# A change to a kernel

A Trainium2 kernel in raw Bass. Each change is traced through the code before it is run; then its result is given, and at the end why.

## The inputs

The reference program's inputs, by name, type and shape:

~~~text
L0_attn_x: float32 [1, 2048, 128]
L0_attn_wq: float32 [128, 128]
L0_attn_wk: float32 [128, 128]
L0_attn_wv: float32 [128, 128]
L0_attn_wo: float32 [128, 128]
L0_attn_w1: float32 [128, 352]
L0_attn_w2: float32 [352, 128]
L0_attn_w3: float32 [128, 352]
L0_attn_ln1_g: float32 [128]
L0_attn_ln1_b: float32 [128]
L0_attn_ln2_g: float32 [128]
L0_attn_ln2_b: float32 [128]
L0_ffn_gate_W: float32 [128, 8]
L0_ffn_mlp_W1: float32 [4, 128, 512]
L0_ffn_mlp_b1: float32 [4, 512]
L0_ffn_mlp_W2: float32 [4, 512, 128]
L0_ffn_mlp_b2: float32 [4, 128]
L0_ffn_kan_ln_g0: float32 [4, 128]
L0_ffn_kan_ln_b0: float32 [4, 128]
L0_ffn_kan_sl_W0: float32 [4, 1024, 256]
L0_ffn_kan_sl_b0: float32 [4, 256]
L0_ffn_kan_ln_g1: float32 [4, 256]
L0_ffn_kan_ln_b1: float32 [4, 256]
L0_ffn_kan_sl_W1: float32 [4, 2048, 128]
L0_ffn_kan_sl_b1: float32 [4, 128]
~~~

## The kernel

This version passes the check below. Parts that the changes do not touch are left out, as marked.

~~~python
from contextlib import ExitStack
import numpy as np
import concourse.bass as bass
from concourse import mybir
ALU = mybir.AluOpType
ACT = mybir.ActivationFunctionType
AX = mybir.AxisListType
F32 = mybir.dt.float32
BF16 = mybir.dt.bfloat16
F16 = mybir.dt.float16
I32 = mybir.dt.int32
U32 = mybir.dt.uint32
P = 128
T = 2048
NT = T // P
C = 128
NE = 8
E2 = NE // 2
TOPK = 2
# ... lines 20 to 25 left out
EPS = 1e-5
MAXB = TOPK * T // P + NE - 1
NS = MAXB + 7
# ... lines 29 to 35 left out
def bc(ap, axis, n):
    a = ap.unsqueeze(axis)
    shape = list(a.shape)
    shape[axis] = n
    return a.to_broadcast(shape)
def constants(nc, k):
    sb, sem = k.sb, k.sem
# ... lines 43 to 45 left out
    k.earlier = sb("earlier", [P, NE, NE])
# ... lines 47 to 52 left out
    k.scan_ones = sb("scan_ones", [P, NT])
# ... lines 54 to 56 left out
def make_constants(pool, k):
# ... lines 58 to 62 left out
    pool.memset(k.scan_ones[:], 1.0).then_inc(k.const_made, 1)
# ... lines 64 to 78 left out
    sb = k.sb
# ... lines 80 to 97 left out
    sb = lambda name, shape: ctx.enter_context(nc.sbuf_tensor(f"{name}_{n}", shape, F32))
# ... lines 99 to 122 left out
def route(nc, k, a, n):
    with ExitStack() as ctx:
        sb = lambda name, shape, dt=F32: ctx.enter_context(nc.sbuf_tensor(f"{name}_{n}", shape, dt))
        ps = lambda name, shape: ctx.enter_context(nc.psum_tensor(f"{name}_{n}", shape, F32))
        sem = lambda name: k.phase_sem(f"{name}_{n}")
        xn = sb("xn", [P, NT, C])
        xnT = sb("xnT", [P, NT * P])
# ... lines 130 to 142 stand in the diff
        prob = sb("prob", [P, NT, NE])
        above = sb("above", [P, NT, NE, NE])
        equal = sb("equal", [P, NT, NE, NE])
        place = sb("place", [P, NT, NE])
        chosen = sb("chosen", [P, NT, NE])
        pick = sb("pick", [P, TOPK, NT, NE])
# ... lines 149 to 158 left out
        at = sb("at", [P, TOPK, NT])
# ... lines 160 to 176 left out
        tab = sb("tab", [P, 2, NS])
        xT_ps = [ps(f"xT_ps{i}", [P, 4 * P]) for i in range(2)]
        logit_ps = ps("logit_ps", [P, NT, NE])
        cum_ps = ps("cum_ps", [P, NT, NE])
        sum_ps = ps("sum_ps", [P, NT, NE])
        found_ps = ps("found_ps", [P, 2, NS])
        var_ready, rstd_ready, xn_ready = sem("var_ready"), sem("rstd_ready"), sem("xn_ready")
# ... lines 184 to 190 stand in the diff
        with nc.Block() as block:
            @block.vector
            def _(dve):
                done = [0]
                def link(ins):
                    done[0] += 1
                    ins.then_inc(step, 1)
                    dve.wait_ge(step, done[0])
                if n == 0:
                    dve.wait_ge(k.x_loaded, 16)
                for t in range(NT):
                    last = nc.vector.bn_stats(st[:, t], k.xs[:, t])
                link(last)
                for t in range(NT):
                    last = nc.vector.bn_aggr(mv[:, t], st[:, t])
# ... lines 206 to 226 stand in the diff
                nc.vector.tensor_tensor(above[:], bc(logit[:], 2, NE), bc(logit[:], 3, NE), ALU.is_gt)
                link(nc.vector.tensor_tensor(equal[:], bc(logit[:], 2, NE), bc(logit[:], 3, NE),
                                             ALU.is_equal))
                nc.vector.tensor_tensor(below[:], logit[:], bc(top[:], 2, NE),
                                        ALU.subtract).then_inc(below_ready, 1)
                dve.wait_ge(k.const_made, k.N_CONST)
                link(nc.vector.tensor_tensor(equal[:], equal[:], bc(k.earlier[:], 1, NT), ALU.mult))
                link(nc.vector.tensor_tensor(above[:], above[:], equal[:], ALU.add))
                link(nc.vector.tensor_reduce(place[:], above[:], AX.X, ALU.add))
# ... lines 236 to 239 left out
                nc.vector.tensor_reduce(is_kan[:], pick[:, :, :, E2:NE], AX.X, ALU.add)
                dve.wait_ge(counts_ready, 1)
                link(nc.vector.tensor_copy(tile_sum[:], sum_ps[:]))
                for e in range(NE):
                    last = nc.vector.tensor_tensor_scan(up_to[:, :, e], k.scan_ones[:], tile_sum[:, :, e],
# ... lines 245 to 274 left out
                for j in range(TOPK):
                    nc.vector.tensor_tensor(in_row[:, j * NT:(j + 1) * NT], bc(row_f[:, j], 2, P),
                                            bc(k.lane_no[:], 1, NT), ALU.is_equal).then_inc(numbers_ready, 1)
# ... lines 278 to 315 left out
                if n == 0:
                    for e in range(E2):
                        dve.wait_ge(summed, e + 1)
                        sums = xT_ps[e % 2]
                        nc.vector.tensor_tensor(k.kan_b0[:, e], k.kan_b0[:, e], sums[:, 0:F2],
                                                ALU.add).then_inc(sum_added, 1)
                        nc.vector.tensor_tensor(k.kan_b1[:, e], k.kan_b1[:, e], sums[:, F2:F2 + C],
                                                ALU.add).then_inc(sum_added, 1)
            @block.sync
            def _(sp):
                if n == 0:
                    sp.dma_start(k.xs[:], a.x[0].rearrange("(t p) c -> p t c", p=P)).then_inc(k.x_loaded, 16)
# ... lines 328 to 330 left out
                rows = k.x_rows.rearrange("(h t p) c -> h p t c", h=2, p=P)
                sp.wait_ge(xn_ready, NT)
                sp.dma_start(rows[0], xn[:]).then_inc(k.rows_in_dram[n], 16)
                load_kan(sp, k, a, n, 1)
                sp.wait_ge(xh_ready, NT)
                sp.dma_start(rows[1], xh[:]).then_inc(k.rows_in_dram[n], 16)
# ... lines 337 to 340 left out
            def _(pool):
# ... lines 342 to 344 left out
                pool.wait_ge(var_ready, 1)
                nc.gpsimd.tensor_tensor(rstd[:], var_eps[:], k.minus_half[:], ALU.pow).then_inc(rstd_ready, 1)
                pool.wait_ge(var_ready, 2)
                nc.gpsimd.tensor_tensor(rstd2[:], var_eps2[:], k.minus_half[:], ALU.pow).then_inc(rstd_ready, 1)
            @block.tensor
            def _(pe):
                pe.wait_ge(k.const_made, k.N_CONST)
                for g in range(NT // 4):
                    if g >= 2:
                        pe.wait_ge(xT_copied, g - 1)
                    for t in range(4 * g, 4 * g + 4):
                        pe.wait_ge(xn_ready, t + 1)
# ... lines 357 to 376 left out
                if n == 0:
                    for e in range(E2):
# ... lines 379 to 385 left out
                        for c in range(F2C):
                            for g in range(G):
                                last = nc.tensor.matmul(sums[:, F2:F2 + C], k.ones[:], k.kan_w1[:, e, c, g],
                                                        start=(c == 0 and g == 0), stop=(c == F2C - 1 and g == G - 1))
                        last.then_inc(summed, 1)
            @block.scalar
            def _(act):
# ... lines 393 to 402 stand in the diff
    return nc.values_load_multi_w_load_instructions(
        row, engines=[eng.engine], min_val=0, max_val=E2 - 1,
        skip_runtime_bounds_check_because="the table counts the experts that end before a block, E2 - 1 at most")[1]
def mlp_blocks(nc, k, a, n):
    with ExitStack() as ctx:
        sb = lambda name, shape, dt=F32: ctx.enter_context(nc.sbuf_tensor(f"{name}_{n}", shape, dt))
        ps = lambda name, shape: ctx.enter_context(nc.psum_tensor(f"{name}_{n}", shape, F32))
        sem = lambda name: k.phase_sem(f"{name}_{n}")
        x_in = [sb(f"m_x_in{u}", [P, C]) for u in range(2)]
# ... lines 412 to 414 left out
        y = [sb(f"m_y{u}", [P, C]) for u in range(2)]
# ... lines 416 to 420 left out
        loaded, stored = ([sem(f"m_{x}{u}") for u in range(2)] for x in ("loaded", "stored"))
# ... lines 422 to 425 left out
        def pairs(eng):
# ... lines 427 to 429 left out
        with nc.Block() as block:
            @block.gpsimd
            def _(pool):
                end = pairs(pool)
                def gather(u, rows):
                    pool.indirect_dma_start(
                        x_in[u][:], None, k.x_rows,
                        bass.IndirectOffsetOnAxis(ap=rows.bitcast(U32), axis=0)).then_inc(loaded[u], 16)
# ... lines 438 to 459 left out
                for u in range(2):
                    pool.wait_ge(loaded[u], end * 16 + 16)
# ... lines 462 to 464 left out
            def _(pe):
                end = pairs(pe)
                def turn(u, nth):
                    pe.wait_ge(loaded[u], nth * 16)
# ... lines 469 to 496 left out
            def _(dve):
# ... lines 498 to 501 left out
                with dve.Fori(0, end) as ii:
                    e_pair = experts(dve, ii)
                    for u in range(2):
# ... lines 505 to 507 left out
                        nc.vector.tensor_tensor(z[:], z_ps[:], k.mlp_b1[:, bass.ds(e, 1)],
                                                ALU.add).then_inc(z_ready, 1)
# ... lines 510 to 513 left out
                        nc.vector.tensor_tensor(y[u][:], y_ps[:], k.mlp_b2[:, bass.ds(e_last, 1)],
                                                ALU.add).then_inc(y_ready, 1)
# ... lines 516 to 525 left out
def kan_blocks(nc, k, a, n):
    with ExitStack() as ctx:
        sb = lambda name, shape, dt=F32: ctx.enter_context(nc.sbuf_tensor(f"{name}_{n}", shape, dt))
        ps = lambda name, shape: ctx.enter_context(nc.psum_tensor(f"{name}_{n}", shape, F32))
        sem = lambda name: k.phase_sem(f"{name}_{n}")
# ... lines 531 to 535 left out
        st = sb("k_st", [P, 6])
        mv = sb("k_mv", [P, 2])
        var_eps = sb("k_var_eps", [P, 1])
        rstd = sb("k_rstd", [P, 1])
# ... lines 540 to 549 left out
        loaded, stored = ([sem(f"k_{x}{u}") for u in range(2)] for x in ("loaded", "stored"))
# ... lines 551 to 553 left out
        z_done, z_ready, stats_done, var_ready = sem("k_z_done"), sem("k_z_ready"), sem("k_stats_done"), sem("k_var_ready")
        mean_ready, rstd_ready, zn_ready = sem("k_mean_ready"), sem("k_rstd_ready"), sem("k_zn_ready")
# ... lines 556 to 560 left out
        def pairs(eng):
# ... lines 562 to 564 left out
        with nc.Block() as block:
            @block.gpsimd
            def _(pool):
# ... lines 568 to 572 left out
                def gather(u):
# ... lines 574 to 576 left out
                    ).then_inc(loaded[u], 16)
                def one_round(i, ii, u, first):
# ... lines 579 to 587 left out
                    pool.wait_ge(var_ready, i + 1)
                    nc.gpsimd.tensor_tensor(rstd[:], var_eps[:], k.minus_half[:, 0:1],
                                            ALU.pow).then_inc(rstd_ready, 1)
# ... lines 591 to 605 left out
                for u in range(2):
                    pool.wait_ge(loaded[u], end * 16 + 16)
# ... lines 608 to 610 left out
            def _(pe):
                end = pairs(pe)
                def turn(u, nth):
                    pe.wait_ge(loaded[u], nth * 16)
# ... lines 615 to 651 left out
            def _(dve):
                end = pairs(dve)
                def affine0(e, blocks_turned):
                    dve.wait_ge(turned, blocks_turned)
                    nc.vector.tensor_scalar(h0T[:], xT_ps[:], k.kan_g0[:, bass.ds(e, 1)],
                                            k.kan_c0[:, bass.ds(e, 1)], ALU.mult, ALU.add).then_inc(h0_ready, 1)
                def square0(before):
                    for h in range(H0):
                        dve.wait_ge(tanh0_done, before + h + 1)
                        part = slice(h * G0, (h + 1) * G0)
                        nc.vector.tensor_tensor(basis0[:, part], tanh0[:, part], tanh0[:, part],
                                                ALU.mult).then_inc(basis0_ready, 1)
# ... lines 664 to 666 left out
                with dve.Fori(0, end) as ii:
                    e_pair = experts(dve, ii)
                    for u in range(2):
# ... lines 670 to 673 left out
                        for h in range(H1):
                            dve.wait_ge(tanh1_done, H1 * i + h + 1)
                            part = slice(h * G1, (h + 1) * G1)
                            nc.vector.tensor_tensor(basis1[:, part], tanh1[:, part], tanh1[:, part],
                                                    ALU.mult).then_inc(basis1_ready, 1)
                        dve.wait_ge(z_done, i + 1)
                        nc.vector.tensor_tensor(z[:], k.kan_b0[:, bass.ds(e, 1)], z_ps[:],
                                                ALU.subtract).then_inc(z_ready, 1)
                        dve.wait_ge(z_ready, i + 1)
                        nc.vector.bn_stats(st[:], z[:]).then_inc(stats_done, 1)
                        dve.wait_ge(h0_ready, 1)
                        dve.wait_ge(stats_done, i + 1)
                        nc.vector.bn_aggr(mv[:], st[:]).then_inc(mean_ready, 1)
                        dve.wait_ge(mean_ready, i + 1)
                        nc.vector.tensor_scalar(var_eps[:], mv[:, 1:2], EPS, None, ALU.add).then_inc(var_ready, 1)
                        square0(H0 * i + H0)
                        dve.wait_ge(rstd_ready, i + 1)
                        nc.vector.tensor_scalar(zn[:], z[:], mv[:, 0:1], rstd[:], ALU.subtract,
                                                ALU.mult).then_inc(zn_ready, 1)
# ... lines 693 to 700 left out
                        nc.vector.tensor_tensor(y[u][:], k.kan_b1[:, bass.ds(e_last, 1)], y_ps[:],
                                                ALU.subtract).then_inc(y_ready, 1)
            @block.scalar
            def _(act):
                end = pairs(act)
                def tanh0_parts():
                    for g in range(G):
                        ins = nc.scalar.activation(tanh0[:, g], h0T[:], ACT.Tanh, bias=float(-0.5 * GRID[g]),
                                                   scale=0.5)
# ... lines 710 to 713 left out
                with act.Fori(0, end) as ii:
                    for u in range(2):
                        i = 2 * ii + u
                        act.wait_ge(h1_ready, i + 1)
                        for g in range(G):
                            ins = nc.scalar.activation(tanh1[:, g], h1T[:], ACT.Tanh, bias=float(-0.5 * GRID[g]),
                                                       scale=0.5)
# ... lines 721 to 725 left out
def combine(nc, k, a, n, out):
    PART = 4
    with ExitStack() as ctx:
        got = ctx.enter_context(nc.sbuf_tensor(f"got_{n}", [P, TOPK, NT, C], F32))
        loaded = [k.phase_sem(f"got_loaded{g}_{n}") for g in range(NT // PART)]
        first_added, x_ready = (k.phase_sem(f"{x}_{n}") for x in ("first_added", "x_ready"))
        rows = k.y_rows[0:TOPK * T].rearrange("(j t p) c -> p j t c", j=TOPK, p=P)
        parts = [slice(g * PART, (g + 1) * PART) for g in range(NT // PART)]
        with nc.Block() as block:
            @block.scalar
            def _(act):
                for g, part in enumerate(parts):
                    act.dma_start(got[:, 1, part], rows[:, 1, part]).then_inc(loaded[g], 16)
            @block.vector
            def _(dve):
                for g in range(NT // PART):
                    dve.wait_ge(loaded[g], 16 * TOPK)
# ... lines 743 to 751 left out
            def _(sp):
                for g, part in enumerate(parts):
                    sp.dma_start(got[:, 0, part], rows[:, 0, part]).then_inc(loaded[g], 16)
                if out is not None:
                    tiles = out[0].rearrange("(t p) c -> p t c", p=P)
                    for g, part in enumerate(parts):
                        sp.wait_ge(x_ready, g + 1)
                        sp.dma_start(tiles[:, part], k.xs[:, part]).then_inc(k.stored_out, 16)
# ... lines 760 to 767 left out
NH = 16
HD = C // NH
PAIRS = NH // 2
WINDOW = 128
assert WINDOW == P
PARTS = 3
RUNS = [(0, 3), (3, 2), (5, 1)]
N_PROD = 6
M_ROW = N_PROD * HD
NEG = -1e30
VW = PARTS * HD + 2
HID = 352
HIDC = [(0, 128), (128, 128), (256, 96)]
QK_G = 4
def layernorm_stats(dve, link, x, st, mv, var_eps, ready):
    for t in range(NT):
        last = dve.bn_stats(st[:, t], x[:, t])
    link(last)
    for t in range(NT):
        last = dve.bn_aggr(mv[:, t], st[:, t])
    link(last)
    dve.tensor_scalar(var_eps[:], mv[:, :, 1], EPS, None, ALU.add).then_inc(ready, 1)
def project(nc, k, a, s):
    with ExitStack() as ctx:
        sb = lambda name, shape, dt=F32: ctx.enter_context(nc.sbuf_tensor(f"a_{name}", shape, dt))
        ps = lambda name, shape: ctx.enter_context(nc.psum_tensor(f"a_{name}", shape, F32))
        sem = lambda name: k.phase_sem(f"a_{name}")
        W4 = 4 * P
# ... lines 796 to 810 stand in the diff
        rest = sb("rest", [P, W4])
        vrest = sb("vrest", [P, W4])
        vrest2 = sb("vrest2", [P, W4])
        nT_ps = ps("nT_ps", [P, W4])
        q_ps = [[ps(f"q_ps{x}{y}", [P, W4]) for y in range(2)] for x in range(2)]
        v_ps = ps("v_ps", [P, 4, C])
        loaded, w_swapped, var_ready, rstd_ready = sem("loaded"), sem("w_swapped"), sem("var_ready"), sem("rstd_ready")
# ... lines 818 to 829 stand in the diff
                sp.dma_start(w[:, 0], a.wq).then_inc(loaded, 16)
# ... lines 831 to 864 stand in the diff
                pool.wait_ge(s.mask_set, 1)
                pool.affine_select(out=s.mask[:], in_=s.mask[:], compare_op=ALU.is_ge, fill=NEG, base=0,
                                   pattern=[[0, 2], [1, 2 * P]], channel_multiplier=-1).then_inc(s.mask_set, 1)
# ... lines 868 to 885 stand in the diff
                def link(ins):
                    done[0] += 1
# ... lines 888 to 910 stand in the diff
                    dve.wait_ge(v_done, g + 1)
                    v = v_ps[:].rearrange("p t (h d) -> p t h d", h=NH)
                    link(nc.vector.tensor_copy(dst[:, :, :, 0:HD], v))
                    nc.vector.tensor_tensor(by_head(vrest[:]), v, dst[:, :, :, 0:HD], ALU.subtract).then_inc(v_used, 1)
                    dve.wait_ge(v_used, g + 1)
                    link(nc.vector.tensor_copy(dst[:, :, :, HD:2 * HD], by_head(vrest[:])))
                    link(nc.vector.tensor_tensor(dst[:, :, :, 2 * HD:3 * HD], by_head(vrest[:]),
                                                 dst[:, :, :, HD:2 * HD], ALU.subtract))
                for u in range(NU):
                    x, g = u % 2, u // 2
                    cols = slice(g * W4, (g + 1) * W4)
                    dve.wait_ge(qk_done, u + 1)
                    if u >= 1:
                        dve.wait_ge(hi_ready, u)
                    nc.vector.tensor_tensor(by_cos[:], q_ps[x][0][:], cos[:, cols], ALU.mult)
                    nc.vector.tensor_tensor(by_sin[:], q_ps[x][1][:], sin[:, cols], ALU.mult).then_inc(qk_used, 1)
                    dve.wait_ge(qk_used, u + 1)
# ... lines 928 to 937 stand in the diff
                def chunk_T(g):
# ... lines 939 to 956 stand in the diff
                    if g:
                        pe.wait_ge(nT_ready, g)
                    for t in range(4):
                        pe.wait_ge(n1_ready, 4 * g + t + 1)
# ... lines 961 to 967 stand in the diff
                        if g + 1 < NCH:
                            chunk_T(g + 1)
                        pe.wait_ge(nT_ready, g + 1)
                        if g:
                            pe.wait_ge(v_used, g)
                        for t in range(4):
                            last = nc.tensor.matmul(v_ps[:, t], n1T[:, (4 * g + t) * P:(4 * g + t + 1) * P], w[:, 2],
                                                    start=True, stop=True)
# ... lines 976 to 983 stand in the diff
        sb = lambda name, shape, dt=F32: ctx.enter_context(nc.sbuf_tensor(f"x_{name}", shape, dt))
        sem = lambda name: k.phase_sem(f"x_{name}")
        minus_max = sb("minus_max", [P, NT, NH])
        mT = sb("mT", [NH, T])
        mrest = sb("mrest", [NH, T])
        mpart = sb("mpart", [NH, PARTS, T], BF16)
        NG = NH // QK_G
# ... lines 991 to 994 left out
        m_dram = nc.dram_tensor("m_parts", [PARTS, NH, T], BF16, kind="Internal").ap()
        with ExitStack() as psctx:
            sc_ps = [psctx.enter_context(nc.psum_tensor(f"x_sc_ps{g}", [P, QK_G, 2 * P], F32)) for g in range(NG)]
            with nc.Block() as block:
# ... lines 999 to 1021 left out
                def _(dve):
                    def reduce(i, first):
                        for g in range(NG):
                            dve.wait_ge(scored, i * NG + g + 1)
                            src = sc_ps[g][:, :, P:] if first else sc_ps[g][:]
                            dst = minus_max[:, bass.ds(i, 1), g * QK_G:(g + 1) * QK_G]
                            nc.vector.tensor_reduce(dst, src, AX.X, ALU.max, negate=True).then_inc(reduced, 1)
# ... lines 1029 to 1032 left out
        with nc.Block() as block:
# ... lines 1034 to 1041 left out
            def _(dve):
# ... lines 1043 to 1049 left out
                nc.vector.tensor_tensor(mrest[:], mT[:], mpart[:, 0], ALU.subtract).then_inc(rest1, 1)
# ... lines 1051 to 1053 left out
                nc.vector.tensor_tensor(mpart[:, 2], mrest[:], mpart[:, 1], ALU.subtract).then_inc(low, 1)
            @block.sync
            def _(sp):
# ... lines 1057 to 1059 left out
                for odd in range(2):
                    row = 64 * odd + M_ROW
                    sp.dma_start(s.q_stack[row:row + PARTS, :, 0:T],
                                 m_dram.rearrange("r (p two) t -> two r p t", two=2)[odd]).then_inc(in_done, 16)
                sp.wait_ge(in_done, 32)
def attend(nc, k, a, s):
    with ExitStack() as ctx:
        sb = lambda name, shape, dt=F32: ctx.enter_context(nc.sbuf_tensor(f"p_{name}", shape, dt))
        ps = lambda name, shape: ctx.enter_context(nc.psum_tensor(f"p_{name}", shape, F32))
        sem = lambda name: k.phase_sem(f"p_{name}")
# ... lines 1070 to 1092 left out
        with nc.Block() as block:
# ... lines 1094 to 1131 left out
            def _(act):
# ... lines 1133 to 1141 left out
                def round_off(j, u, g, first):
# ... lines 1143 to 1145 left out
                    nc.scalar.copy(hi[u][:, head_slice(g)], prob[g][:]).then_inc(hi_act, 1)
# ... lines 1147 to 1156 left out
            def _(pool):
                def one_round(j, u, first, second):
                    pool.wait_ge(hi_act, j * 2 + 1)
                    nc.gpsimd.tensor_tensor(low[u][:, head_slice(0)], prob[0][:], hi[u][:, head_slice(0)],
                                            ALU.subtract).then_inc(low_pool, 1)
# ... lines 1162 to 1200 left out
def finish_attention(nc, k, a, s):
    with ExitStack() as ctx:
        sb = lambda name, shape, dt=F32: ctx.enter_context(nc.sbuf_tensor(f"f_{name}", shape, dt))
        ps = lambda name, shape: ctx.enter_context(nc.psum_tensor(f"f_{name}", shape, F32))
        sem = lambda name: k.phase_sem(f"f_{name}")
        W4 = 4 * P
        NCH = NT // 4
        attT = sb("attT", [P, W4])
        st = sb("st", [P, NT, 6])
        mv = sb("mv", [P, NT, 2])
        var_eps = sb("var_eps", [P, NT])
        rstd = sb("rstd", [P, NT])
# ... lines 1213 to 1221 left out
        var_ready, rstd_ready, n2_ready = sem("var_ready"), sem("rstd_ready"), sem("n2_ready")
# ... lines 1223 to 1226 left out
        with nc.Block() as block:
            @block.tensor
            def _(pe):
# ... lines 1230 to 1242 left out
                pe.wait_ge(h_ready, NCH)
# ... lines 1244 to 1265 left out
            def _(act):
                for g in range(NCH):
# ... lines 1268 to 1270 left out
                    nc.scalar.copy(attT[:], T_ps[:]).then_inc(aT_ready, 1)
                for g in range(NCH):
                    act.wait_ge(nT_done, g + 1)
                    nc.scalar.activation(n2T[:], T_ps[:], ACT.Identity, bias=k.ln_vec[:, 3:4],
                                         scale=k.ln_vec[:, 2:3]).then_inc(nT_ready, 1)
# ... lines 1276 to 1282 left out
            def _(pool):
                pool.wait_ge(var_ready, 1)
                nc.gpsimd.tensor_tensor(rstd[:], var_eps[:], k.minus_half[:], ALU.pow).then_inc(rstd_ready, 1)
            @block.vector
            def _(dve):
                done = [0]
                def link(ins):
                    done[0] += 1
                    ins.then_inc(step, 1)
                    dve.wait_ge(step, done[0])
                for g in range(NCH):
                    dve.wait_ge(wo_done, g + 1)
                    part = slice(4 * g, 4 * g + 4)
                    last = nc.vector.tensor_tensor(s.res[:, part], s.res[:, part], w_ps[:], ALU.add)
                    last.then_inc(h_ready, 1)
                dve.wait_ge(h_ready, NCH)
                layernorm_stats(nc.vector, link, s.res, st, mv, var_eps, var_ready)
                link(nc.vector.tensor_tensor(k.xs[:], k.xs[:], s.res[:], ALU.add))
                dve.wait_ge(rstd_ready, 1)
                for g in range(NCH):
# ... lines 1303 to 1308 left out
                    for c, (at, size) in enumerate(HIDC):
# ... lines 1310 to 1312 left out
                        nc.vector.tensor_tensor(hid[0:size, c], gate[0:size, c], u3_ps[(3 * g + c) % 2][0:size],
                                                ALU.mult).then_inc(hid_ready, 1)
                    dve.wait_ge(y_done, g + 1)
                    part = slice(4 * g, 4 * g + 4)
                    nc.vector.tensor_tensor(k.xs[:, part], k.xs[:, part], w_ps[:], ALU.add).then_inc(x_ready, 1)
def attention(nc, k, a):
    with ExitStack() as ctx:
        sb = lambda name, shape, dt=F32: ctx.enter_context(nc.sbuf_tensor(f"s_{name}", shape, dt))
        s = Names()
        s.res = sb("res", [P, NT, C])
# ... lines 1323 to 1354 left out
def macaron(nc, a, out):
    with ExitStack() as ctx:
        k = Names()
        k.sb = lambda name, shape, dt=F32: ctx.enter_context(nc.sbuf_tensor(name, shape, dt))
        k.sem = lambda name: ctx.enter_context(nc.semaphore(name))
        k.x_rows = nc.dram_tensor("x_rows", [2 * T, C], F32, kind="Internal").ap()
        k.y_rows = nc.dram_tensor("y_rows", [ROWS_OUT, C], F32, kind="Internal").ap()
        k.xs = k.sb("xs", [P, NT, C])
# ... lines 1363 to 1377 left out
def kernel(**inputs):
# ... lines 1379 to 1381 left out
    arrays, a = {}, Names()
    for name in _INS:
        data = np.ascontiguousarray(inputs[name])
        arrays[f"in_{name}_dram"] = data
        handle = nc.dram_tensor(f"in_{name}_dram", data.shape, mybir.dt.from_np(data.dtype), kind="ExternalInput")
        a.__dict__[name.removeprefix("L0_attn_").removeprefix("L0_ffn_")] = handle.ap()
    by_channel = [np.asarray(inputs[f"L0_ffn_kan_ln_{v}"]).reshape(E2, -1, P).transpose(2, 1, 0)
                  for v in ("g0", "b0", "g1", "b1")]
    arrays["in_kan_ln_dram"] = np.ascontiguousarray(np.concatenate(by_channel, axis=1))
    a.kan_ln = nc.dram_tensor("in_kan_ln_dram", arrays["in_kan_ln_dram"].shape, F32, kind="ExternalInput").ap()
    arrays["in_attn_ln_dram"] = np.ascontiguousarray(np.stack(
        [np.asarray(inputs[f"L0_attn_{v}"]) for v in ("ln1_g", "ln1_b", "ln2_g", "ln2_b")], axis=1))
    a.attn_ln = nc.dram_tensor("in_attn_ln_dram", (C, 4), F32, kind="ExternalInput").ap()
    freqs = 1.0 / np.float32(10000.0) ** (np.arange(0, HD, 2, dtype=np.float32) / np.float32(HD))
# ... lines 1396 to 1403 stand in the diff
    return r.results[0]["out_0_dram"]
~~~

## The check

Each version is built for the chip and then run in the instruction-level simulator with its race detector on. The run must end, and the outputs must be finite and agree with the reference within bounds. A version can fail by a data race, a semaphore race, a deadlock, NaN or inf, wrong values, a read of memory that it has not written, or a refusal by the build. The simulator fills memory that was never written with NaN and refuses most reads of bytes that still belong to an earlier tile.

## Change 1, to the kernel above

~~~diff
--- before.py
+++ after.py
@@ -130,13 +130,11 @@
         xh = sb("xh", [P, NT, C])
         st = sb("st", [P, NT, 6])
         mv = sb("mv", [P, NT, 2])
-        st2 = sb("st2", [P, NT, 6])
-        mv2 = sb("mv2", [P, NT, 2])
         var_eps = sb("var_eps", [P, NT])
         var_eps2 = sb("var_eps2", [P, NT])
         rstd = sb("rstd", [P, NT])
         rstd2 = sb("rstd2", [P, NT])
-        shift2 = sb("shift2", [P, NT])
+        rstd_sq = sb("rstd_sq", [P, NT])
         logit = sb("logit", [P, NT, NE])
         top = sb("top", [P, NT])
         below = sb("below", [P, NT, NE])
@@ -184,7 +182,7 @@
         xT_ready, xT_copied = sem("xT_ready"), sem("xT_copied")
         logits_ready, below_ready, prob_ready = sem("logits_ready"), sem("below_ready"), sem("prob_ready")
         chosen_ready, counts_ready = sem("chosen_ready"), sem("counts_ready")
-        shift2_ready, xh_ready = sem("shift2_ready"), sem("xh_ready")
+        xh_ready = sem("xh_ready")
         numbers_ready, found_ready = sem("numbers_ready"), sem("found_ready")
         summed, sum_added = sem("summed"), sem("sum_added")
         step = sem("step")
@@ -206,21 +204,13 @@
                 link(last)
                 nc.vector.tensor_scalar(var_eps[:], mv[:, :, 1], EPS, None, ALU.add).then_inc(var_ready, 1)
                 dve.wait_ge(rstd_ready, 1)
+                link(nc.vector.tensor_tensor(rstd_sq[:], rstd[:], rstd[:], ALU.mult))
+                link(nc.vector.tensor_tensor(var_eps2[:], mv[:, :, 1], rstd_sq[:], ALU.mult))
+                nc.vector.tensor_scalar(var_eps2[:], var_eps2[:], EPS, None, ALU.add).then_inc(var_ready, 1)
                 for t in range(NT):
                     last = nc.vector.tensor_scalar(xn[:, t], k.xs[:, t], mv[:, t, 0:1], rstd[:, t:t + 1],
                                                    ALU.subtract, ALU.mult)
                     last.then_inc(xn_ready, 1)
-                dve.wait_ge(xn_ready, NT)
-                for t in range(NT):
-                    last = nc.vector.bn_stats(st2[:, t], xn[:, t])
-                link(last)
-                for t in range(NT):
-                    last = nc.vector.bn_aggr(mv2[:, t], st2[:, t])
-                link(last)
-                nc.vector.tensor_scalar(var_eps2[:], mv2[:, :, 1], EPS, None, ALU.add).then_inc(var_ready, 1)
-                dve.wait_ge(rstd_ready, 2)
-                nc.vector.scalar_tensor_tensor(shift2[:], mv2[:, :, 0], -1.0, rstd2[:],
-                                               ALU.mult, ALU.mult).then_inc(shift2_ready, 1)
                 dve.wait_ge(logits_ready, 1)
                 link(nc.vector.tensor_copy(logit[:], logit_ps[:]))
                 nc.vector.tensor_reduce(top[:], logit[:], AX.X, ALU.max)
@@ -393,10 +383,9 @@
                 for g in range(NT // 4):
                     act.wait_ge(xT_ready, g + 1)
                     nc.scalar.copy(xnT[:, g * 4 * P:(g + 1) * 4 * P], xT_ps[g % 2][:]).then_inc(xT_copied, 1)
-                act.wait_ge(shift2_ready, 1)
+                act.wait_ge(rstd_ready, 2)
                 for t in range(NT):
-                    nc.scalar.activation(xh[:, t], xn[:, t], ACT.Identity, bias=shift2[:, t:t + 1],
-                                         scale=rstd2[:, t:t + 1]).then_inc(xh_ready, 1)
+                    nc.scalar.activation(xh[:, t], xn[:, t], ACT.Copy, scale=rstd2[:, t:t + 1]).then_inc(xh_ready, 1)
                 act.wait_ge(below_ready, 1)
                 nc.scalar.activation(prob[:], below[:], ACT.Exp).then_inc(prob_ready, 1)
 def load_experts(nc, eng, row):
@@ -796,15 +785,17 @@
         NCH = NT // 4
         n1 = sb("n1", [P, NT, C])
         n1T = sb("n1T", [P, T])
-        w = sb("w", [P, 5, C])
+        w = sb("w", [P, 3, C])
+        wp = sb("wp", [P, 4, C])
         cos = sb("cos", [P, T])
         sin = sb("sin", [P, T])
         st = sb("st", [P, NT, 6])
         mv = sb("mv", [P, NT, 2])
-        mv2 = sb("mv2", [P, NT, 2])
+        rstd_sq = sb("rstd_sq", [P, NT])
+        scale = sb("scale", [P, NT])
         var_eps = sb("var_eps", [P, NT])
         rstd = sb("rstd", [P, 2, NT])
-        part = sb("part", [P, 2, PARTS, W4], BF16)
+        part = sb("part", [P, 2, PARTS, 2 * W4], BF16)
         by_cos = sb("by_cos", [P, W4])
         by_sin = sb("by_sin", [P, W4])
         turned_ = sb("turned", [P, W4])
@@ -818,12 +809,17 @@
         n1_ready, nT_done, nT_ready = sem("n1_ready"), sem("nT_done"), sem("nT_ready")
         qk_done, qk_used, v_done, v_used = sem("qk_done"), sem("qk_used"), sem("v_done"), sem("v_used")
         rot_ready, hi_ready, rest_ready, mid_ready = sem("rot_ready"), sem("hi_ready"), sem("rest_ready"), sem("mid_ready")
-        parts_ready, parts_out, k_cleared, q_cleared = sem("parts_ready"), sem("parts_out"), sem("k_cleared"), sem("q_cleared")
+        parts_ready, k_cleared, q_cleared = sem("parts_ready"), sem("k_cleared"), sem("q_cleared")
+        parts_out = [sem(f"parts_out{x}") for x in range(2)]
+        v_set, k_ones = sem("v_set"), sem("k_ones")
         stacked = sem("stacked")
         v_hi, v_rest, v_mid, v_rest2, v_split = sem("v_hi"), sem("v_rest"), sem("v_mid"), sem("v_rest2"), sem("v_split")
         step = sem("step")
-        parts_dram = nc.dram_tensor("qk_parts", [2, PARTS, C, T], BF16, kind="Internal").ap()
+        stack_dram = nc.dram_tensor("qk_stack", [2, 2, N_PROD, HD * PAIRS, T], BF16, kind="Internal").ap()
+        N_RUNS = len(RUNS)
         NU = 2 * NCH
+        def key_rows(r0, r1, odd):
+            return s.k_stack[r0:r1].bitcast(F32).rearrange("r (p two) t -> r two p t", two=2)[:, odd]
         with nc.Block() as block:
             @block.sync
             def _(sp):
@@ -831,34 +827,36 @@
                 sp.dma_start(w[:, 1], a.wk).then_inc(loaded, 16)
                 sp.dma_start(w[:, 2], a.wv).then_inc(loaded, 16)
                 sp.dma_start(k.ln_vec[:], a.attn_ln).then_inc(loaded, 16)
-                for tab, src in ((cos, a.cos), (sin, a.sin)):
-                    for h in range(NH):
-                        sp.dma_start(tab[h * HD:(h + 1) * HD], src).then_inc(loaded, 16)
+                sp.dma_start(cos[:], a.cos).then_inc(loaded, 16)
+                sp.dma_start(sin[:], a.sin).then_inc(loaded, 16)
                 sp.dma_start(s.wo[:], a.wo).then_inc(s.tail_loaded, 16)
                 sp.dma_start(s.w1[:], a.w1).then_inc(s.tail_loaded, 16)
                 sp.dma_start(s.w3[:], a.w3).then_inc(s.tail_loaded, 16)
                 for c, (at, size) in enumerate(HIDC):
                     sp.dma_start(s.w2[0:size, c], a.w2[at:at + size]).then_inc(s.tail_loaded, 16)
-                sp.wait_ge(k_cleared, 4)
-                sp.wait_ge(q_cleared, 1)
-                for u in range(NU):
-                    x, g = u % 2, u // 2
-                    sp.wait_ge(parts_ready, u + 1)
-                    cols = slice(g * W4, (g + 1) * W4)
-                    sp.dma_start(parts_dram[x, :, :, cols].rearrange("r c t -> c r t"), part[:, x]).then_inc(parts_out, 16)
-                    sp.wait_ge(parts_out, 16 * u + 16)
-                    for odd in range(2):
-                        for r, (c0, cn) in enumerate(RUNS):
-                            for c in range(cn):
-                                row = 64 * odd + (c0 + c) * HD
-                                src = parts_dram[x, c if x == 0 else r, :, cols].rearrange(
-                                    "(p two d) t -> two d p t", two=2, d=HD)[odd]
-                                if x == 0:
-                                    dst = s.q_stack[row:row + HD, :, cols]
-                                else:
-                                    dst = s.k_stack[row:row + HD, odd::2, cols]
-                                sp.dma_start(dst, src).then_inc(stacked, 16)
-                sp.wait_ge(stacked, 16 * NU * 2 * N_PROD)
+                for h in range(NCH // 2):
+                    cols = slice(2 * h * W4, 2 * (h + 1) * W4)
+                    for x, stack in enumerate((s.q_stack, s.k_stack)):
+                        sp.wait_ge(parts_ready, 2 * (2 * h + 1) + x + 1)
+                        for odd in range(2):
+                            rows = slice(64 * odd, 64 * (odd + 1))
+                            for run, (c0, cn) in enumerate(RUNS):
+                                src = part[rows, x, 0:cn] if x == 0 else bc(part[rows, x, run], 1, cn)
+                                sp.dma_start(stack_dram[x, odd, c0:c0 + cn, :, cols].rearrange("c k t -> k c t"),
+                                             src).then_inc(parts_out[x], 16)
+                        sp.wait_ge(parts_out[x], 16 * 2 * N_RUNS * (h + 1))
+                        if h == 0:
+                            if x == 0:
+                                sp.wait_ge(q_cleared, 1)
+                            else:
+                                sp.wait_ge(k_cleared, 2)
+                                sp.wait_ge(k_ones, 2)
+                        for odd in range(2):
+                            rows = slice(64 * odd, 64 * odd + M_ROW)
+                            dst = stack[rows, :, cols] if x == 0 else stack[rows, odd::2, cols]
+                            sp.dma_start(dst, stack_dram[x, odd, :, :, cols].rearrange(
+                                "c (d p) t -> (c d) p t", d=HD)).then_inc(stacked, 16)
+                sp.wait_ge(stacked, 16 * NCH * 2)
             @block.gpsimd
             def _(pool):
                 pool.memset(s.mask[:], 0.0).then_inc(s.mask_set, 1)
@@ -868,18 +866,16 @@
                 pool.wait_ge(s.mask_set, 2)
                 pool.affine_select(out=s.mask[:], in_=s.mask[:], compare_op=ALU.is_ge, fill=NEG, base=WINDOW,
                                    pattern=[[0, 2], [-1, 2 * P]], channel_multiplier=1).then_inc(s.mask_set, 1)
+                pool.memset(s.q_stack[:].bitcast(F32), 0.0).then_inc(q_cleared, 1)
                 pool.wait_ge(var_ready, 1)
                 nc.gpsimd.tensor_tensor(rstd[:, 0], var_eps[:], k.minus_half[:], ALU.pow).then_inc(rstd_ready, 1)
                 pool.wait_ge(var_ready, 2)
                 nc.gpsimd.tensor_tensor(rstd[:, 1], var_eps[:], k.minus_half[:], ALU.pow).then_inc(rstd_ready, 1)
                 ones2 = float(np.array([0x3F803F80], np.uint32).view(np.float32)[0])
-                words = s.k_stack[:].bitcast(F32).rearrange("r (p two) t -> r two p t", two=2)
-                pool.memset(s.q_stack[:].bitcast(F32), 0.0).then_inc(q_cleared, 1)
-                pool.wait_ge(q_cleared, 1)
-                for m, (r0, r1, odd, value) in enumerate(((32, 64, 0, ones2), (64, 128, 0, 0.0),
-                                                          (96, 128, 1, ones2), (0, 64, 1, 0.0))):
-                    pool.memset(words[r0:r1, odd], value).then_inc(k_cleared, 1)
-                    pool.wait_ge(k_cleared, m + 1)
+                pool.wait_ge(rstd_ready, 2)
+                pool.memset(key_rows(32, 64, 0), ones2).then_inc(k_ones, 1)
+                pool.wait_ge(k_ones, 1)
+                pool.memset(key_rows(96, 128, 1), ones2).then_inc(k_ones, 1)
             @block.vector
             def _(dve):
                 done = [0]
@@ -888,23 +884,29 @@
                     ins.then_inc(step, 1)
                     dve.wait_ge(step, done[0])
                 nc.vector.tensor_copy(s.ident16[:], k.ident[:]).then_inc(s.ident16_ready, 1)
-                nc.vector.memset(s.v_parts[:], 1.0)
                 layernorm_stats(nc.vector, link, k.xs, st, mv, var_eps, var_ready)
                 dve.wait_ge(rstd_ready, 1)
+                link(nc.vector.tensor_tensor(rstd_sq[:], rstd[:, 0], rstd[:, 0], ALU.mult))
+                link(nc.vector.tensor_tensor(var_eps[:], mv[:, :, 1], rstd_sq[:], ALU.mult))
+                nc.vector.tensor_scalar(var_eps[:], var_eps[:], EPS, None, ALU.add).then_inc(var_ready, 1)
                 for t in range(NT):
-                    last = nc.vector.tensor_scalar(s.res[:, t], k.xs[:, t], mv[:, t, 0:1], rstd[:, 0, t:t + 1],
-                                                   ALU.subtract, ALU.mult)
-                link(last)
-                layernorm_stats(nc.vector, link, s.res, st, mv2, var_eps, var_ready)
+                    nc.vector.tensor_scalar(s.res[:, t], k.xs[:, t], mv[:, t, 0:1], rstd[:, 0, t:t + 1],
+                                            ALU.subtract, ALU.mult)
                 dve.wait_ge(rstd_ready, 2)
+                link(nc.vector.tensor_tensor(scale[:], rstd[:, 0], rstd[:, 1], ALU.mult))
                 for t in range(NT):
-                    nc.vector.tensor_scalar(n1[:, t], s.res[:, t], mv2[:, t, 0:1], rstd[:, 1, t:t + 1],
+                    nc.vector.tensor_scalar(n1[:, t], k.xs[:, t], mv[:, t, 0:1], scale[:, t:t + 1],
                                             ALU.subtract, ALU.mult).then_inc(n1_ready, 1)
-                dve.wait_ge(loaded, 16 * (4 + 2 * NH))
+                dve.wait_ge(loaded, 16 * 6)
                 link(nc.vector.tensor_scalar(w[:, 0], w[:, 0], float(HD) ** -0.5, None, ALU.mult))
-                pairs = w[:].rearrange("p m (c two) -> p m c two", two=2)
-                nc.vector.tensor_copy(pairs[:, 3:5, :, 0], pairs[:, 0:2, :, 1])
-                nc.vector.tensor_copy(pairs[:, 3:5, :, 1], pairs[:, 0:2, :, 0]).then_inc(w_swapped, 1)
+                for x in range(2):
+                    src = w[:, x].rearrange("r (p o e f) -> r o e f p", p=PAIRS, o=2, f=2)
+                    same = wp[:, x].rearrange("r (o e f p) -> r o e f p", p=PAIRS, o=2, f=2)
+                    swapped = wp[:, 2 + x].rearrange("r (o e f p) -> r o e f p", p=PAIRS, o=2, f=2)
+                    for f in range(2):
+                        nc.vector.tensor_copy(same[:, :, :, f], src[:, :, :, f]).then_inc(w_swapped, 1)
+                        nc.vector.tensor_copy(swapped[:, :, :, f], src[:, :, :, 1 - f]).then_inc(w_swapped, 1)
+                dve.wait_ge(v_set, 1)
                 def values(g):
                     dst = s.v_parts[:, g * 4 + 1:(g + 1) * 4 + 1]
                     by_head = lambda x: x.rearrange("p (t h d) -> p t h d", t=4, h=NH)
@@ -928,10 +930,12 @@
                     nc.vector.tensor_tensor(turned_[:], by_cos[:], by_sin[:], ALU.add).then_inc(rot_ready, 1)
                     if x == 0:
                         values(g)
+                    half = slice((g % 2) * W4, (g % 2 + 1) * W4)
                     dve.wait_ge(hi_ready, u + 1)
-                    nc.vector.tensor_tensor(rest[:], turned_[:], part[:, x, 0], ALU.subtract).then_inc(rest_ready, 1)
+                    nc.vector.tensor_tensor(rest[:], turned_[:], part[:, x, 0, half],
+                                            ALU.subtract).then_inc(rest_ready, 1)
                     dve.wait_ge(mid_ready, u + 1)
-                    nc.vector.tensor_tensor(part[:, x, 2], rest[:], part[:, x, 1],
+                    nc.vector.tensor_tensor(part[:, x, 2, half], rest[:], part[:, x, 1, half],
                                             ALU.subtract).then_inc(parts_ready, 1)
             @block.scalar
             def _(act):
@@ -939,18 +943,25 @@
                     act.wait_ge(nT_done, g + 1)
                     nc.scalar.activation(n1T[:, g * W4:(g + 1) * W4], nT_ps[:], ACT.Identity,
                                          bias=k.ln_vec[:, 1:2], scale=k.ln_vec[:, 0:1]).then_inc(nT_ready, 1)
-                act.wait_ge(loaded, 16 * (4 + 2 * NH))
+                nc.scalar.copy(s.v_parts[:].rearrange("p t h d -> p (t h d)"),
+                               k.scan_ones[:, 0:1].to_broadcast([P, (NT + 1) * NH * VW])).then_inc(v_set, 1)
+                for r0, r1, odd in ((64, 128, 0), (0, 64, 1)):
+                    nc.scalar.activation(key_rows(r0, r1, odd),
+                                         bc(bc(k.scan_ones[r0:r1, 0], 1, T // 2), 1, PAIRS),
+                                         ACT.Copy, scale=0.0).then_inc(k_cleared, 1)
+                act.wait_ge(loaded, 16 * 6)
                 chunk_T(0)
                 for u in range(NU):
                     x, g = u % 2, u // 2
                     if x == 0 and g + 1 < NCH:
                         chunk_T(g + 1)
                     act.wait_ge(rot_ready, u + 1)
-                    if u >= 2:
-                        act.wait_ge(parts_out, 16 * (u - 1))
-                    nc.scalar.copy(part[:, x, 0], turned_[:]).then_inc(hi_ready, 1)
+                    half = slice((g % 2) * W4, (g % 2 + 1) * W4)
+                    if g % 2 == 0 and g:
+                        act.wait_ge(parts_out[x], 16 * 2 * N_RUNS * (g // 2))
+                    nc.scalar.copy(part[:, x, 0, half], turned_[:]).then_inc(hi_ready, 1)
                     act.wait_ge(rest_ready, u + 1)
-                    nc.scalar.copy(part[:, x, 1], rest[:]).then_inc(mid_ready, 1)
+                    nc.scalar.copy(part[:, x, 1, half], rest[:]).then_inc(mid_ready, 1)
             @block.tensor
             def _(pe):
                 def chunk_T(g):
@@ -961,7 +972,7 @@
                         last = nc.tensor.transpose(nT_ps[:, t * P:(t + 1) * P], n1[:, 4 * g + t], k.ident[:])
                     last.then_inc(nT_done, 1)
                 chunk_T(0)
-                pe.wait_ge(w_swapped, 1)
+                pe.wait_ge(w_swapped, 8)
                 for u in range(NU):
                     x, g = u % 2, u // 2
                     if x == 0:
@@ -976,8 +987,8 @@
                         last.then_inc(v_done, 1)
                     if u >= 2:
                         pe.wait_ge(qk_used, u - 1)
-                    nc.tensor.matmul(q_ps[x][0][:], w[:, x], n1T[:, g * W4:(g + 1) * W4], start=True, stop=True)
-                    nc.tensor.matmul(q_ps[x][1][:], w[:, 3 + x], n1T[:, g * W4:(g + 1) * W4], start=True,
+                    nc.tensor.matmul(q_ps[x][0][:], wp[:, x], n1T[:, g * W4:(g + 1) * W4], start=True, stop=True)
+                    nc.tensor.matmul(q_ps[x][1][:], wp[:, 2 + x], n1T[:, g * W4:(g + 1) * W4], start=True,
                                      stop=True).then_inc(qk_done, 1)
 def maxima(nc, k, a, s):
     with ExitStack() as ctx:
@@ -1396,8 +1407,9 @@
     angle = np.outer(np.arange(T, dtype=np.float32), freqs.astype(np.float32)).astype(np.float64).T
     cos, sin = np.cos(angle), np.sin(angle)
     for name, table in (("cos", np.stack([cos, cos], 1)), ("sin", np.stack([-sin, sin], 1))):
-        arrays[f"in_{name}_dram"] = np.ascontiguousarray(table.reshape(HD, T).astype(np.float32))
-        a.__dict__[name] = nc.dram_tensor(f"in_{name}_dram", (HD, T), F32, kind="ExternalInput").ap()
+        by_channel = table.reshape(HD, T).astype(np.float32)
+        arrays[f"in_{name}_dram"] = np.ascontiguousarray(np.tile(np.repeat(by_channel, PAIRS, axis=0), (2, 1)))
+        a.__dict__[name] = nc.dram_tensor(f"in_{name}_dram", (C, T), F32, kind="ExternalInput").ap()
     out = nc.dram_tensor("out_0_dram", (1, T, C), F32, kind="ExternalOutput").ap()
     macaron(nc, a, out)
     r = run_bass_kernel_spmd(nc, [arrays], core_ids=[0])
~~~

### Trace

1. Hunks, in order.
 - route buffers: `st2`, `mv2`, `shift2` go; `rstd_sq` [P,16] is added.
 - route semaphores: `shift2_ready` goes.
 - route vector: `var_eps2` is now var·rstd² + EPS; the second bn pass and its waits on `xn_ready` and `rstd_ready` 2 go.
 - route scalar: waits `rstd_ready` 2; `xh` becomes a Copy scaled by `rstd2`.
 - project buffers: `w` [P,3,C], `wp` [P,4,C], `rstd_sq`, `scale`, and `part` twice as wide; `mv2` goes.
 - project semaphores: `parts_out` becomes two, `v_set` and `k_ones` are new; `stack_dram` replaces `parts_dram`; `key_rows` is new.
 - project sync: two full table loads, and stacking in halves through DRAM.
 - project gpsimd: `q_stack` memset earlier; zeroing of `k_stack` leaves for scalar.
 - project vector: analytic second norm, permuted weights, `v_set` wait, `half` slices.
 - project scalar: fills `v_parts`, zeroes `k_stack` parts, `half` slices.
 - project tensor: `w_swapped` 8, operands from `wp`.
 - host: cos and sin tables are [128, 2048].

2. Route statistics. Vector waits `rstd_ready` 1, then links `rstd_sq` and `var_eps2`. The in-place EPS add therefore reads completed bytes, and its increment takes `var_ready` to 2. Pool waits for 2 before the second pow, giving `rstd_ready` 2. Vector needs only value 1, so there is no cycle. The mean of `xn` is zero up to rounding and its variance is var·rstd², so dropping the shift is sound arithmetic.

3. Does scalar still see finished `xn`? The removed `shift2_ready` carried `xn_ready` 16, and `rstd_ready` 2 can come before the `xn` loop. But scalar has first waited `xT_ready` 1 to 4, and tensor transposes each tile after `pe.wait_ge(xn_ready, t + 1)`, up to 16. The fourth group's `act.wait_ge(xT_ready, g + 1)` closes it. `rstd2` itself is closed by `act.wait_ge(rstd_ready, 2)`. A per-partition [P,1] scale is an operand that ACTIVATE takes, and Copy is a listed function.

4. Project statistics. `var_eps` is overwritten by vector after `rstd_ready` 1. Could Pool still be reading the old value? No: that increment is on Pool's reading pow. The product is linked, EPS is added, `var_ready` becomes 2, and Pool writes `rstd[:, 1]` while vector reads only `rstd[:, 0]`. `scale` is written after `rstd_ready` 2 and linked before `n1` reads it. `s.res` no longer has a link, but no printed instruction of this block reads it now; the VectorE queue is strict FIFO by the Trainium skill's PSUM page, and later incremented vector instructions follow it.

5. Weights. The `loaded` count is 3 weights + `ln_vec` + cos + sin = 6, hence 96 on both engines. `src` splits a channel as (p o e f) = 8·2·4·2 = 128, with head 2p+o and depth (e f). `same` and `swapped` are (o e f p), so an output partition is 64·o + 8·d + p. Each copy has [128,2,4,8] on both sides. Increments: 2·2·2 = 8, which tensor waits for. `w[:, 0]` is scaled and linked first. `w[:, 2]` stays head-major for the values.

6. Tables: `np.repeat` by 8 puts depth d at rows 8d..8d+7, and `tile` (2,1) gives 128 rows, so row 64·o + 8d + p holds depth d. This agrees with step 5. The signs (-sin, sin) pair with the `1 - f` swap as before.

7. Halves of `part`. u=0,1 (g=0) use columns 0:512; u=2,3 use 512:1024; u=4,5 return to 0:512. Sync at h=0 waits `parts_ready` 3 for x=0 (u=0 and 2 complete) and 4 for x=1; at h=1, 7 and 8. Each x sends 2 odd × 3 runs = 6 DMAs, so `parts_out[x]` reaches 96, then 192, matching 16·2·3·(h+1). Scalar at u=4 waits `parts_out[0]` 96, at u=5 `parts_out[1]` 96. For u=6,7 the same waits already cover the other half. Vector's write of part index 2 follows `hi_ready`, so it inherits the guard. Separate semaphores for the two x keep one set of completions from filling the other.

8. Can this block for ever? Sync at h=0, x=0 needs `parts_ready` 3, which scalar and vector reach without `parts_out`. `q_cleared` precedes all Pool waits on `var_ready`. For x=1, `k_cleared` 2 is signalled before scalar's main loop and `k_ones` 2 after `rstd_ready` 2. Vector's `v_set` wait is met by scalar's first instruction. Tensor's chunk 0 depends on `n1_ready`, which vector raises before waiting on `v_set`. No cycle.

9. DRAM layout. The write view is [64, cn, 1024]; its source is `part[rows, x, 0:cn]` for x=0 and `part[rows, x, run]` broadcast to cn for x=1, the same choice as the old `c if x == 0 else r`. A repeated source is permitted. The read view "(c d) p t" merges c stride 64T with d stride 8T, d=8, giving 48 rows of [8, 1024]; the destinations are [48, 8, 1024]. Row 64·odd + 8c + d agrees with the old rows. Reading waits for the full 96(h+1). `stacked`: 2·2·2 = 8 DMAs, 128 = 16·4·2.

10. `k_stack` initialisation. Scalar zeroes rows 64–127 of even heads and 0–63 of odd heads; Pool puts ones in rows 32–63 even and 96–127 odd. Do scalar's (64–127, even) and Pool's (96–127, odd) overlap? The partitions do, but the bytes are interleaved heads, and `[:, odd]` selects disjoint ones. Pool orders its own pair with `k_ones` 1. Stacking over rows 32–47 and 96–111 follows `k_ones` 2. The scalar input is [64, 8, 1024] of ones times 0.0, finite, provided `k_stack` holds T columns; its declaration is left out.

11. `v_parts` fill: 17·16·26 = 7072 elements, matching indices up to tile 16 and `VW` 26, if the hidden declaration is NT+1 tiles. `k.scan_ones` is a Pool constant; its ordering rests on phases: route's vector waits `const_made`, and this block's use of `k.ident` and `k.minus_half` is likewise without a local wait. `macaron`'s call order is left out.

12. Space. Project bytes: four 8192 arrays 32768, weights 3584, statistics 832, `part` 12288, six temporaries 12288 = 61760. Attention arrays, with inferred shapes, are about 128848, and `xs` 8192: about 198800 of about 212,800. The remaining constants are partly hidden; those printed are at most a few hundred bytes each, so about 14 KB of room looks enough, but the exact total cannot be formed.

13. Weighing: no printed line leads to a failure. The riskiest new access is `part` being rewritten at g=2 under the outgoing DMAs, closed by `act.wait_ge(parts_out[x], 16 * 2 * N_RUNS * (g // 2))`. The residual doubts are hidden shapes and how finely the detector separates interleaved heads in `k_stack`. The forecast is a pass.

Verdict before the run: it passes the check (chance of passing: 84 in 100).

### Result

The version passed the check.

## Why change 1 passed

A near version failed with a data race:

~~~text
RaceCondition: Serialization hazard (Pool instruction with Q7 core 2 writing SBUF partitions 32-47 then Pool instruction with Q7 core 0 writing SBUF partitions 32-47): the earlier instruction is Pool instruction #165 and engine Pool is only synchronized with Pool instructions through #164 when the current instruction issues; two Q7 cores both reading, or both writing, the same 16 SBUF partitions at the same time can corrupt data and hang the Pool engine (seen on trn2 hardware). Make the Pool engine wait for the earlier instruction's completion before it issues the current one.
Earlier instruction:
[cut]
~~~

From that version to this one:

~~~diff
--- before.py
+++ after.py
@@ -812,5 +812,5 @@
         parts_ready, k_cleared, q_cleared = sem("parts_ready"), sem("k_cleared"), sem("q_cleared")
         parts_out = [sem(f"parts_out{x}") for x in range(2)]
-        v_set = sem("v_set")
+        v_set, k_ones = sem("v_set"), sem("k_ones")
         stacked = sem("stacked")
         v_hi, v_rest, v_mid, v_rest2, v_split = sem("v_hi"), sem("v_rest"), sem("v_mid"), sem("v_rest2"), sem("v_split")
@@ -850,5 +850,6 @@
                                 sp.wait_ge(q_cleared, 1)
                             else:
-                                sp.wait_ge(k_cleared, 4)
+                                sp.wait_ge(k_cleared, 2)
+                                sp.wait_ge(k_ones, 2)
                         for odd in range(2):
                             rows = slice(64 * odd, 64 * odd + M_ROW)
@@ -872,7 +873,8 @@
                 nc.gpsimd.tensor_tensor(rstd[:, 1], var_eps[:], k.minus_half[:], ALU.pow).then_inc(rstd_ready, 1)
                 ones2 = float(np.array([0x3F803F80], np.uint32).view(np.float32)[0])
-                pool.wait_ge(q_cleared, 1)
-                pool.memset(key_rows(32, 64, 0), ones2).then_inc(k_cleared, 1)
-                pool.memset(key_rows(96, 128, 1), ones2).then_inc(k_cleared, 1)
+                pool.wait_ge(rstd_ready, 2)
+                pool.memset(key_rows(32, 64, 0), ones2).then_inc(k_ones, 1)
+                pool.wait_ge(k_ones, 1)
+                pool.memset(key_rows(96, 128, 1), ones2).then_inc(k_ones, 1)
             @block.vector
             def _(dve):
~~~

The change moves the `q_stack` memset ahead of the two Pool pows. In the kernel before it, `pool.wait_ge(q_cleared, 1)` came after those pows and waited for the last full-width Pool instruction before the `k_stack` memsets. After the move that wait would no longer cover the pow into `rstd[:, 1]`.

A Pool operand that starts at partition 0 has core 2 on partitions 32-47. `key_rows(32, 64, 0)` starts at 32, so core 0 serves them. This is the message's pair of cores: #165 is likely the second pow and the later instruction likely the first ones memset. Synchronisation only "through #164" fits the first pow, which `var_ready` 2 orders through vector's wait on `rstd_ready` 1.

The near version waits `q_cleared` 1 there. This version waits `rstd_ready` 2, which the second pow raises on completion. The rule comes from the message; the Trainium skill's GPSIMD page agrees that consecutive Pool instructions are no barrier between cores.

That wait also covers `key_rows(96, 128, 1)` against the pow. `pool.wait_ge(k_ones, 1)` orders two memsets on disjoint partitions, so it is not what this message required; dropping it alone was not run.

On a chip. No chip run of this version is shown, and a pass in the simulator leaves that open.

The trace in hindsight. The forecast was right, but the real risk was never tested. Step 8 mentions "`k_ones` 2 after `rstd_ready` 2" only to rule out a deadlock, and step 10 checks that the scalar and Pool bytes are disjoint and that "Pool orders its own pair", without comparing the start-32 memset with the start-0 pow before it. Step 13 named the rewrite of `part` as riskiest; its guard does hold, at 96 for each `x`.



Steps 10, 11 and 12 rested on unprinted declarations, and step 11 on the unprinted phase order. The pass settles those doubts for the build and simulator: shapes, space, the order of `scan_ones`, and the detector's handling of interleaved heads.

To carry over. When a change reorders Pool instructions or moves a memset away from the wait on it, map the cores of neighbouring Pool operands from their start partitions.
